# A change to a kernel

A Trainium2 kernel in raw Bass. Each change is traced through the code before it is run; then its result is given, and at the end why.

## The inputs

From the reference program:

~~~python
kernel_name = 'mk_flamingo_gated_d2_seqx_r4_c89df9'
~~~

The reference program's inputs, by name, type and shape:

~~~text
x: float32 [8, 112, 512]
ctx_512: float32 [8, 375, 128]
g_xattn: float32 [2]
g_ffn: float32 [2]
L0_xattn_Wq: float32 [2048, 512]
L0_xattn_w_kc_q: float32 [16, 128, 384]
L0_xattn_w_kc_kv: float32 [16, 128, 128]
L0_xattn_W_qr: float32 [16, 384, 64]
L0_xattn_W_kr: float32 [16, 128, 64]
L0_xattn_Wo: float32 [512, 2048]
L0_ffn_w1: float32 [2048, 512]
L0_ffn_b1: float32 [2048]
L0_ffn_w2: float32 [512, 2048]
L0_ffn_b2: float32 [512]
L1_xattn_Wq: float32 [2048, 512]
L1_xattn_w_kc_q: float32 [16, 128, 384]
L1_xattn_w_kc_kv: float32 [16, 128, 128]
L1_xattn_W_qr: float32 [16, 384, 64]
L1_xattn_W_kr: float32 [16, 128, 64]
L1_xattn_Wo: float32 [512, 2048]
L1_ffn_W0: float32 [2048, 512]
L1_ffn_bias0: float32 [2048]
L1_ffn_W1: float32 [512, 2048]
L1_ffn_bias1: float32 [512]
~~~

## The kernel

This version passes the check below. Parts that the changes do not touch are left out, as marked.

~~~python
from contextlib import ExitStack
import concourse.bass as bass
from concourse import mybir
ALU = mybir.AluOpType
ACT = mybir.ActivationFunctionType
AX_X = mybir.AxisListType.X
F32 = mybir.dt.float32
F16 = mybir.dt.float16
BF16 = mybir.dt.bfloat16
ds = bass.ds
P = 128
B, S, D = 8, 112, 512
L, DC = 375, 128
H, K, DCQ, R = 16, 128, 384, 64
F = 2048
T = B * S
NT = T // P
HALF = T // 2
LC, LP = 3, L // 3
LPAD = L + 1
DK = D // P
QK = DCQ // P
FK = F // P
PAIRS = H // 2
ABS_W = 512
N_ABS = 2 * D * F // (P * ABS_W)
WC = 4
W_SCALE = 64.0
M_SCALE = 1024.0
P_SCALE = 2.0 ** 14
KV_SCALE = 64.0
MAGIC = 1.5 * 2.0 ** 23
EPS = 1e-5
TURN, SCORES, EXPS, NORM = ("T",), ("X",), ("E",), ("N",)
def ropes(u, *blocks):
    return [("B", u, j) for j in blocks]
TENSOR = ([
# ... lines 38 to 55 left out
SCALAR = ([
# ... lines 57 to 74 left out
VECTOR = ([
# ... lines 76 to 93 left out
GPSIMD = ([
# ... lines 95 to 106 left out
MARKS = ("X", "T", "E", "N", "H", "L", "V")
SPLIT_KINDS = ("A", "C", "U", "M", "Q", "R")
def flamingo(nc, x_d, out_d, w, tab):
    with ExitStack() as ctx:
        def sb(name, shape, dt):
            return ctx.enter_context(nc.sbuf_tensor(name, shape, dt))
        def sem(name):
            return ctx.enter_context(nc.semaphore(name))
# ... lines 115 to 130 left out
        rinv = sb("rinv", [P, 2, 2], F32)
        SCRATCH = 17152
        arena = sb("arena", [P, 22528], F32)
        scratch = sb("scratch", [P, SCRATCH], F32)
# ... lines 135 to 195 left out
        ps = ctx.enter_context(nc.psum_tensor("ps", [P, 8, 512], F32))
# ... lines 197 to 208 left out
        s_gate = sem("gates_done")
        def load_pair(sp, layer, q, free=None):
            order = ("qr", "kcq", "wq") if layer == 1 or free is not None else ("wq", "kcq", "qr")
            for n in order + ("kckv", "wo"):
# ... lines 213 to 229 left out
            def __init__(self, tag):
                self.stat = sem(f"{tag}_stats")
                self.moments = sem(f"{tag}_moments")
                self.var = sem(f"{tag}_var_eps")
                self.rstd = sem(f"{tag}_rstd")
                self.normed = sem(f"{tag}_normed")
                self.turned = sem(f"{tag}_transposed")
                self.high = sem(f"{tag}_high")
                self.low = sem(f"{tag}_low")
# ... lines 239 to 242 left out
        def norm_stats(dve, m, t, x):
            nc.vector.bn_stats(n_st[:, t, :], x[:, t, :]).then_inc(m.stat, 1)
            dve.wait_ge(m.stat, t + 1)
            nc.vector.bn_aggr(n_mv[:, t, :], n_st[:, t, :]).then_inc(m.moments, 1)
            dve.wait_ge(m.moments, t + 1)
            nc.vector.tensor_scalar(n_ve[:, t:t + 1], n_mv[:, t, 1:2], EPS, None,
                                    ALU.add).then_inc(m.var, 1)
        def norm_rstd(pool, m, t):
            pool.wait_ge(m.var, t + 1)
            nc.gpsimd.tensor_tensor(n_rstd[:, t:t + 1], n_ve[:, t:t + 1], half_neg[:, 0:1],
                                    ALU.pow).then_inc(m.rstd, 1)
        def norm_apply(dve, m, t, x):
            dve.wait_ge(m.rstd, t + 1)
            if t >= 2:
                dve.wait_ge(m.turned, t - 1)
            nc.vector.tensor_scalar(xn_sb[:, t % 2, :], x[:, t, :], n_mv[:, t, 0:1],
                                    n_rstd[:, t:t + 1], ALU.subtract,
                                    ALU.mult).then_inc(m.normed, 1)
        def norm_turn(pe, m, t, bank, free, banks=1):
            pe.wait_ge(m.normed, t + 1)
            if t >= banks:
                pe.wait_ge(free, t + 1 - banks)
            for c in range(DK):
                last = nc.tensor.transpose(ps[:, bank, c * P:(c + 1) * P],
                                           xn_sb[:, t % 2, c * P:(c + 1) * P], eye)
            last.then_inc(m.turned, 1)
        def norm_high(act, m, t, bank):
            act.wait_ge(m.turned, t + 1)
            nc.scalar.activation(xnT[:, 0, :, t * P:(t + 1) * P],
                                 ps[:, bank, :].rearrange("p (c n) -> p c n", c=DK),
                                 ACT.Copy).then_inc(m.high, 1)
        def norm_low(dve, m, t, bank):
            dve.wait_ge(m.high, t + 1)
            nc.vector.tensor_tensor(xnT[:, 1, :, t * P:(t + 1) * P],
                                    ps[:, bank, :].rearrange("p (c n) -> p c n", c=DK),
                                    xnT[:, 0, :, t * P:(t + 1) * P],
                                    ALU.subtract).then_inc(m.low, 1)
        n0 = Norm("n0")
        s_const = sem("constants_made")
# ... lines 282 to 288 left out
        KV_ROWS = ((0, 112), (112, LP))
        def start_sync(sp):
            sp.dma_start(x_first[:, 0:3], xt_d[:, 0:3]).then_inc(s_x[0], 16)
            sp.dma_start(ident[:, :], tab["ident"]).then_inc(s_ident, 16)
            sp.dma_start(x_first[:, 3:NT], xt_d[:, 3:NT]).then_inc(s_x[1], 16)
            load_pair(sp, 0, 0)
# ... lines 295 to 307 left out
        def start_gpsimd(pool):
# ... lines 309 to 325 left out
            for b in range(0, B, 2):
                nc.gpsimd.tensor_tensor(kvn[0:LP, b:b + 2], kvn[0:LP, b:b + 2],
                                        kvt[0:LP, b:b + 2], ALU.add).then_inc(kv_roped, 1)
        def start_vector(dve):
            dve.wait_ge(s_x[0], 16)
# ... lines 331 to 344 left out
        def start_tensor(pe):
            pe.wait_ge(s_ident, 16)
            for t in range(NT):
                norm_turn(pe, n0, t, 6 + t % 2, n0.low, banks=2)
        def kv_turn(pe, b):
            pe.wait_ge(n0.low, NT)
            pe.wait_ge(kv_roped, b // 2 + 1)
            if b >= 2:
                pe.wait_ge(kv_low, b - 1)
            for c in range(LC):
                last = nc.tensor.transpose(ps[:, 6 + b % 2, c * LP:(c + 1) * LP],
                                           kvn[0:LP, b, c, :], ident[0:LP, 0:LP])
            last.then_inc(kv_turned, 1)
        def kv_halves(act, b):
            act.wait_ge(kv_turned, b + 1)
            nc.scalar.activation(kvT[:, 0, b * L:(b + 1) * L], ps[:, 6 + b % 2, 0:L],
                                 ACT.Copy).then_inc(kv_high, 1)
        def kvn_high(act, b):
            act.wait_ge(kv_roped, b // 2 + 1)
            nc.scalar.activation(kvn_hi[0:LP, b:b + 2], kvn[0:LP, b:b + 2], ACT.Copy,
                                 scale=KV_SCALE).then_inc(kvn_halved, 1)
        def kvn_low(dve, b):
            dve.wait_ge(kvn_halved, b // 2 + 1)
            nc.vector.scalar_tensor_tensor(
                kvn_lo[0:LP, b:b + 2].rearrange("p b c d -> p (b c d)"),
                kvn[0:LP, b:b + 2].rearrange("p b c d -> p (b c d)"), KV_SCALE,
                kvn_hi[0:LP, b:b + 2].rearrange("p b c d -> p (b c d)"),
                ALU.mult, ALU.subtract).then_inc(kvn_split, 1)
        def kv_lows(dve, b):
            dve.wait_ge(kv_high, b + 1)
            nc.vector.tensor_tensor(kvT[:, 1, b * L:(b + 1) * L], ps[:, 6 + b % 2, 0:L],
                                    kvT[:, 0, b * L:(b + 1) * L],
                                    ALU.subtract).then_inc(kv_low, 1)
        asum = stat[:, 216:248]
        w_absed = sem("ternary_weights_abs")
        abs_loaded = [sem(f"ternary_part_loaded{i}") for i in range(2)]
        def attention(layer):
            groups = [g for slot in TENSOR[layer] for g in slot if g[0] not in MARKS]
            order = [g for g in groups if g[0] not in ("S", "K")]
            NG = len(order)
            at = {g: i for i, g in enumerate(order)}
            bank_of = {g: 2 + i % 4 for i, g in enumerate(groups)}
            N_THIS = at["C" if layer == 0 else "Q", 1] + 1
# ... lines 388 to 390 left out
            NS = len(split_order)
# ... lines 392 to 417 left out
            def nth(q, per, k):
                return q * per + k + 1
            def nth_group(q, g):
                return nth(q, NG, at[g]) + (NG if g in this else 0)
            def nth_split(q, g):
                return nth(q, NS, split_at[g]) + (NS if g in this else 0)
            def batch(p, s, back):
                return (p, s - back) if s >= back else (p - 1, s - back + B)
            def is_batch(p):
                return not isinstance(p, int) or 0 <= p < PAIRS
            def first(p):
                return isinstance(p, int) and p < 0
            kv_behind = {5: (0, 1), 6: (2, 3, 4), 7: (5, 6, 7)}
            def runs(p, g):
                if g[0] == "S":
                    return is_batch(batch(p, g[1], 3)[0])
                return is_batch(pair_of(p, g))
            def pair_of(p, g):
                return p if g in this or (g[0] == "K" and g[1] >= 2) else p + 1
            def bank(p, g):
                return ps[:, bank_of[g], :]
            def sums_ps(s):
                return bank(0, ("S", s))[:, 0:2 * S].rearrange("p (h n) -> p h n", h=2)
# ... lines 441 to 462 left out
            def pieces(p, g):
                kind, n = g[0], g[1]
                src = bank(p, g)
                if kind == "A":
                    return src[:, 0:HALF], qhk_hi[:, n % 2, :], qhk_lo[:, n % 2, :], 1.0 / W_SCALE
                if kind in ("C", "Q"):
                    half = slice(n * B // 2, (n + 1) * B // 2)
                    return (src[:, 0:HALF].rearrange("p (b n) -> p b n", b=B // 2),
                            qr_hi[:, half, 0:S], qr_lo[:, half, 0:S], c_scale)
                if kind == "R":
                    return src[:, 0:2 * R], wkr_hi, wkr_lo, W_SCALE
                return src, mq_hi, mq_lo, M_SCALE
            with nc.Block() as block:
# ... lines 476 to 480 left out
                        def free(n):
                            if n == "qr":
                                sp.wait_ge(group_done, nth_group(q - 1, ("R", 0)))
                            elif n in ("kckv", "wo"):
                                sp.wait_ge(group_done, nth_group(q - 1, last_u))
                            elif layer == 0:
                                sp.wait_ge(split_lo, nth(q - 1, 2, 0 if n == "wq" else 1))
                            else:
                                sp.wait_ge(group_done,
                                           nth_group(q - 1, ("M" if n == "wq" else "W", 0)))
                        load_pair(sp, layer, q, free)
                @block.tensor
                def _(pe):
# ... lines 494 to 507 left out
                    def keys(p, g):
                        q, b = pair_of(p, g), g[1]
                        wait_bank(pe, p, g)
                        pe.wait_ge(group_out, nth_group(q, ("R", 0)))
                        if layer == 0 and first(p):
                            pe.wait_ge(kv_low, b + 1)
                        for i, (v, j) in enumerate(((wkr_hi, 0), (wkr_hi, 1), (wkr_lo, 0))):
                            last = nc.tensor.matmul(bank(p, g)[:, 0:L], v,
                                                    kvT[:, j, b * L:(b + 1) * L],
                                                    start=(i == 0), stop=(i == 2))
                        last.then_inc(k_done, 1)
                    def turn(p, s):
                        pe.wait_ge(prob_done, nth(p, B, s))
                        pe.wait_ge(turn_out, nth(p, B, s))
                        for c in range(LC):
                            for hh in range(2):
                                last = nc.tensor.transpose(
                                    turn_ps[0:LP, c, hh * S:(hh + 1) * S],
                                    prob[0:S, s % 2, hh, c * LP:(c + 1) * LP], ident[0:S, 0:S])
                        last.then_inc(turn_done, 1)
                    def weigh(it, slot):
                        p, s = batch(it, slot, 3)
                        pe.wait_ge(turn_out, nth(p, B, s) + 1)
                        if layer == 0 and isinstance(p, int) and p == 0:
                            pe.wait_ge(kvn_split, s // 2 + 1)
                        wait_bank(pe, it, ("S", slot))
                        for c in range(LC):
                            cols = slice(c * 2 * S, (c + 1) * 2 * S)
                            for i, (kv, pr) in enumerate(((kvn_hi, probT_hi), (kvn_hi, probT_lo),
                                                          (kvn_lo, probT_hi))):
                                last = nc.tensor.matmul(bank(it, ("S", slot))[:, 0:2 * S],
                                                        kv[0:LP, s, c, :],
                                                        pr[0:LP, s % 2, cols],
                                                        start=(c == 0 and i == 0),
                                                        stop=(c == LC - 1 and i == 2))
                        last.then_inc(sum_done, 1)
                    def three(out, lhs, rhs, chunks):
                        n = 0
                        for c in range(chunks):
                            for i, j in ((0, 0), (0, 1), (1, 0)):
                                last = nc.tensor.matmul(out, lhs[i](c), rhs[j](c), start=(n == 0),
                                                        stop=(n == 3 * chunks - 1))
                                n += 1
                        return last
                    def group(p, g):
# ... lines 553 to 556 left out
                        if kind == "K":
                            keys(p, g)
                            return
                        q, hh = pair_of(p, g), n % 2
                        out = bank(p, g)
                        wait_bank(pe, p, g)
                        if layer == 0 and first(p) and g == ("A", 0):
                            pe.wait_ge(n0.low, (HALF + P - 1) // P)
                        if kind == "A":
                            pe.wait_ge(split_lo, nth(q, 2, 0))
                            cols = slice((n // 2) * HALF, (n // 2 + 1) * HALF)
                            last = three(out[:, 0:HALF],
                                         [lambda c, v=v: v[:, c, hh * K:(hh + 1) * K]
                                          for v in (wq_hi, wq_lo)],
                                         [lambda c, i=i: xnT[:, i, c, cols] for i in range(2)], DK)
# ... lines 572 to 578 left out
                        if kind == "B":
# ... lines 580 to 582 left out
                            last = three(out[:, 0:HALF],
                                         [lambda c, v=v: v[:, hh, j * P:(j + 1) * P]
                                          for v in (kcq_hi, kcq_lo)],
                                         [lambda c, v=v: v[:, n % 2, :]
# ... lines 587 to 605 left out
                        if kind == "U":
                            pe.wait_ge(raw["kckv"], nth(q, 1, 0) * 16)
                            pe.wait_ge(raw["wo"], nth(q, 1, 0) * 16)
                            last = nc.tensor.matmul(out, raw_kckv[:, hh, :], raw_wo[:, hh, :],
                                                    start=True, stop=True)
                        if kind == "W":
# ... lines 612 to 632 left out
                    def iteration(p, slots=range(B)):
                        for s in slots:
                            for g in TENSOR[layer][s]:
                                if g[0] == "X":
                                    if is_batch(p):
                                        scores(p, s)
                                elif g[0] == "T":
                                    if is_batch(batch(p, s, 2)[0]):
                                        turn(*batch(p, s, 2))
                                elif g[0] not in MARKS and runs(p, g):
                                    group(p, g)
                            if layer == 0 and first(p):
                                for b in kv_behind.get(s, ()):
                                    kv_turn(pe, b)
                    if layer == 0:
                        start_tensor(pe)
                    pe.sem_inc(group_done, N_THIS)
                    pe.sem_inc(turn_done, 2)
                    pe.sem_inc(sum_done, 2)
                    iteration(-1)
                    pe.wait_ge(group_out, NG)
                    if layer == 0:
                        pe.wait_ge(kv_low, B)
                    iteration(0)
                    with pe.Fori(1, PAIRS - 1) as p:
                        iteration(p)
                    iteration(PAIRS - 1)
                    iteration(PAIRS, range(3))
                @block.scalar
                def _(act):
                    def exps(p, s):
                        act.wait_ge(max_done, nth(p, B, s))
                        act.wait_ge(turn_done, nth(p, B, s))
                        for hh in range(2):
                            last = nc.scalar.activation(
                                prob[0:S, s % 2, hh, :], scores_ps[0:S, hh, 0:L], ACT.Exp,
                                bias=mxn[0:S, s % 2, hh:hh + 1],
                                accum_out=rsum[0:S, s % 2, hh:hh + 1])
                        last.then_inc(exp_done, 1)
                    def turned_out(p, s):
                        act.wait_ge(turn_done, nth(p, B, s) + 2)
                        act.wait_ge(sum_done, nth(p, B, s))
                        nc.scalar.activation(
                            probT_hi[0:LP, s % 2, :].rearrange("p (c n) -> p c n", c=LC),
                            turn_ps[0:LP, :, 0:2 * S], ACT.Copy,
                            scale=P_SCALE).then_inc(turn_high, 1)
                    def sums_high(p, s, slot):
                        act.wait_ge(sum_done, nth(p, B, s) + 2)
                        nc.scalar.activation(ctx_hi[:, ds(2 * p, 2), s * S:(s + 1) * S],
                                             sums_ps(slot), ACT.Copy,
                                             scale=1.0 / (P_SCALE * KV_SCALE)).then_inc(sum_high, 1)
                    def keys_out(p, g):
                        q, b = pair_of(p, g), g[1]
                        act.wait_ge(k_done, nth(q, B, b))
                        if not (first(p) or (isinstance(q, int) and q == 0 and b < 2)):
                            act.wait_ge(k_ready, nth(q, B, b - 2))
                        nc.scalar.activation(kr[:, b % 2, 0:L], bank(p, g)[:, 0:L], ACT.Copy,
                                             scale=1.0 / W_SCALE).then_inc(k_out, 1)
                    def group_hi(p, g):
                        if g[0] == "S":
                            sums_high(*batch(p, g[1], 3), g[1])
                        if g[0] == "K":
                            keys_out(p, g)
                        if g[0] not in SPLIT_KINDS:
                            return
                        q = pair_of(p, g)
                        act.wait_ge(group_done, nth_group(q, g))
                        if g[0] == "U":
                            nc.scalar.activation(u_hi[:, ds(2 * q + g[1], 1), :],
                                                 bank(p, g)[:, None, :], ACT.Copy,
                                                 scale=W_SCALE).then_inc(group_high, 1)
                        else:
                            src, hi, _, scale = pieces(p, g)
                            nc.scalar.activation(hi, src, ACT.Copy, scale=scale)\
                                .then_inc(group_high, 1)
                    def weights_high(q, n):
                        name = ("wq", "kcq")[n]
                        act.wait_ge(raw[name], nth(q, 1, 0) * 16)
                        if not (isinstance(q, int) and q == 0):
                            act.wait_ge(group_done, nth_group(q - 1, (("A", 3), ("B", 3, 3))[n]))
                        if n == 0:
                            dst, src = wq_hi.rearrange("p c n -> p (c n)"), raw_wq
                        else:
                            dst, src = kcq_hi.rearrange("p c n -> p (c n)"), raw_kcq
                        nc.scalar.activation(dst, src, ACT.Copy,
                                             scale=W_SCALE).then_inc(split_hi, 1)
                    def iteration(p, slots=range(B)):
                        for s in slots:
                            for g in SCALAR[layer][s]:
                                if g[0] == "T":
                                    if is_batch(batch(p, s, 2)[0]):
                                        turned_out(*batch(p, s, 2))
                                elif g[0] == "E":
                                    if is_batch(p):
                                        exps(p, s)
                                elif g[0] == "H":
                                    if is_batch(p + 1):
                                        weights_high(p + 1, g[1])
                                elif g[0] == "V":
                                    if is_batch(p):
                                        absolute(p, g[1])
                                elif g[0] not in MARKS and runs(p, g):
                                    group_hi(p, g)
                            if layer == 0 and first(p):
                                for b in kv_behind.get(s, ()):
                                    kv_halves(act, b)
                                    if b % 2:
                                        kvn_high(act, b - 1)
                    def load_abs(p, i):
                        act.dma_start(wabs[:, i % 2:i % 2 + 1, :],
                                      w["w12"][ds(p, 1), :, i * ABS_W:(i + 1) * ABS_W]
                                      .rearrange("a p n -> p a n")).then_inc(abs_loaded[i % 2], 16)
                    def absolute(p, i):
                        if not (isinstance(p, int) and p == PAIRS - 1 and i == 3):
                            if not (isinstance(p, int) and p == 0 and i == 0):
                                act.wait_ge(w_absed, 4 * p + i)
                            load_abs(*((p, i + 1) if i < 3 else (p + 1, 0)))
                        act.wait_ge(abs_loaded[i % 2], 32 * p + 16 * (i // 2) + 16)
                        nc.scalar.activation(wabs[:, i % 2, :], wabs[:, i % 2, :], ACT.Abs,
                                             accum_out=asum[:, ds(4 * p + i, 1)])\
                            .then_inc(w_absed, 1)
# ... lines 754 to 767 left out
                def _(dve):
                    def maxima(p, s):
                        dve.wait_ge(scores_done, nth(p, B, s))
                        nc.vector.tensor_reduce(mxn[0:S, s % 2, :], scores_ps[0:S, :, 0:L],
                                                AX_X, ALU.max, negate=True).then_inc(max_done, 1)
                    def reciprocal(p, s):
                        dve.wait_ge(exp_done, nth(p, B, s) + 1)
                        nc.vector.reciprocal(rinv[0:S, s % 2, :],
                                             rsum[0:S, s % 2, :]).then_inc(recip_done, 1)
                    def sums_low(p, s, slot):
                        dve.wait_ge(sum_high, nth(p, B, s))
                        nc.vector.scalar_tensor_tensor(
                            ctx_lo[:, ds(2 * p, 2), s * S:(s + 1) * S], sums_ps(slot),
                            1.0 / (P_SCALE * KV_SCALE),
                            ctx_hi[:, ds(2 * p, 2), s * S:(s + 1) * S],
                            ALU.mult, ALU.subtract).then_inc(sum_out, 1)
                    def rope(p, q, g):
                        _, u, j = g
                        src = bank(p, g)[:, 0:HALF].rearrange("p (b n) -> p b n", b=B // 2)
                        for dst, t in (((roped[:, u % 2, 0], 0), (turned[:, 1], 4)),
                                       ((roped[:, u % 2, 1], 1), (turned[:, 0], 3)),
                                       ((roped[:, u % 2, 2], 2),),
                                       ((turned[:, 2], 5),))[j]:
                            last = nc.vector.tensor_tensor(
                                dst.rearrange("p (b n) -> p b n", b=B // 2), src,
                                ropeq[:, t:t + 1, :].to_broadcast([P, B // 2, S]), ALU.mult)
                        return last
                    def group_lo(p, g):
                        kind, n = g[0], g[1]
                        if kind == "S":
                            sums_low(*batch(p, n, 3), n)
                            return
                        if kind == "K":
                            return
                        q = pair_of(p, g)
                        if kind in SPLIT_KINDS:
                            dve.wait_ge(group_high, nth_split(q, g))
                            if kind == "U":
                                h = ds(2 * q + n, 1)
                                nc.vector.scalar_tensor_tensor(
                                    u_lo[:, h, :], bank(p, g)[:, None, :], W_SCALE, u_hi[:, h, :],
                                    ALU.mult, ALU.subtract).then_inc(group_out, 1)
                            else:
                                src, hi, lo, scale = pieces(p, g)
                                nc.vector.scalar_tensor_tensor(
                                    lo, src, scale, hi, ALU.mult,
                                    ALU.subtract).then_inc(group_out, 1)
                            return
                        dve.wait_ge(group_done, nth_group(q, g))
                        if kind == "G":
                            nc.vector.tensor_copy(wqr.rearrange("p c n -> p (c n)"),
                                                  bank(p, g)[:, 0:DCQ]).then_inc(group_out, 1)
                        if kind == "W":
                            nc.vector.tensor_copy(w_sb, bank(p, g)[:, 0:2 * R])\
                                .then_inc(group_out, 1)
                        if kind == "B":
                            if g[2] in (0, 3) and not (first(p) and n == 0):
                                dve.wait_ge(rope_add, nth(q, 8, 2 * (n - 1) + g[2] // 3))
                            rope(p, q, g).then_inc(group_out, 1)
                    def turned_low(p, s):
                        dve.wait_ge(turn_high, nth(p, B, s))
                        nc.vector.scalar_tensor_tensor(
                            probT_lo[0:LP, s % 2, :].rearrange("p (c n) -> p c n", c=LC),
                            turn_ps[0:LP, :, 0:2 * S], P_SCALE,
                            probT_hi[0:LP, s % 2, :].rearrange("p (c n) -> p c n", c=LC),
                            ALU.mult, ALU.subtract).then_inc(turn_out, 1)
                    def weights_low(q, n):
                        dve.wait_ge(split_hi, nth(q, 2, n))
                        hi, lo, src = ((wq_hi, wq_lo, raw_wq), (kcq_hi, kcq_lo, raw_kcq))[n]
                        nc.vector.scalar_tensor_tensor(
                            lo.rearrange("p c n -> p (c n)"), src, W_SCALE,
                            hi.rearrange("p c n -> p (c n)"), ALU.mult,
                            ALU.subtract).then_inc(split_lo, 1)
                    def iteration(p, slots=range(B)):
                        for s in slots:
                            for g in VECTOR[layer][s]:
                                if g[0] == "X":
                                    if is_batch(p):
                                        maxima(p, s)
                                elif g[0] == "T":
                                    if is_batch(batch(p, s, 2)[0]):
                                        turned_low(*batch(p, s, 2))
                                    if layer == 0 and isinstance(p, int) and p == 0 and s < B // 2:
                                        kvn_low(dve, 2 * s)
                                elif g[0] == "N":
                                    if is_batch(p):
                                        reciprocal(p, s)
                                elif g[0] == "L":
                                    if is_batch(p + 1):
                                        weights_low(p + 1, g[1])
                                elif g[0] not in MARKS and runs(p, g):
                                    group_lo(p, g)
                            if layer == 0 and first(p):
                                for b in kv_behind.get(s, ()):
                                    kv_lows(dve, b)
                    if layer == 0:
                        start_vector(dve)
                    dve.sem_inc(turn_out, 1)
                    dve.sem_inc(group_out, N_THIS)
                    iteration(-1)
                    iteration(0)
                    with dve.Fori(1, PAIRS - 1) as p:
                        iteration(p)
                    iteration(PAIRS - 1)
                    iteration(PAIRS, range(3))
                @block.gpsimd
                def _(pool):
                    def add(q, u, second):
                        pool.wait_ge(group_out, nth_group(q, ("B", u, 3 if second else 1)))
                        rows = slice(2, 3) if second else slice(0, 2)
                        nc.gpsimd.tensor_tensor(roped[:, u % 2, rows], roped[:, u % 2, rows],
                                                turned[:, rows], ALU.add).then_inc(rope_add, 1)
                    def keys_split(q, b):
                        pool.wait_ge(k_out, nth(q, B, b))
                        pool.sem_inc(taken, 1)
                        nc.gpsimd.tensor_copy(kr_hi[:, b % 2, 0:L], kr[:, b % 2, 0:L])\
                            .then_inc(k_high, 1)
                        pool.wait_ge(k_high, nth(q, B, b))
                        nc.gpsimd.tensor_tensor(kr_lo[:, b % 2, 0:L], kr[:, b % 2, 0:L],
                                                kr_hi[:, b % 2, 0:L],
                                                ALU.subtract).then_inc(k_ready, 1)
                    def normalise(p, s):
                        pool.wait_ge(recip_done, nth(p, B, s))
                        pool.sem_inc(taken, 1)
                        for hh in range(2):
                            last = nc.gpsimd.tensor_scalar(
                                prob[0:S, s % 2, hh, :], prob[0:S, s % 2, hh, :],
                                rinv[0:S, s % 2, hh:hh + 1], None, ALU.mult)
                        last.then_inc(prob_done, 1)
                    def iteration(p, slots=range(B)):
                        for s in slots:
                            for g in GPSIMD[layer][s]:
                                if g[0] == "N":
                                    if is_batch(p):
                                        normalise(p, s)
                                elif g[0] == "B" and runs(p, g):
                                    add(pair_of(p, g), g[1], g[2] == 3)
                                elif g[0] == "K" and runs(p, g):
                                    keys_split(pair_of(p, g), g[1])
                    if layer == 0:
                        start_gpsimd(pool)
                        pool.wait_ge(n0.turned, NT)
                    nc.gpsimd.memset(qr_hi[:, :, S:P], 0.0)
                    nc.gpsimd.memset(qr_lo[:, :, S:P], 0.0).then_inc(padded, 1)
                    iteration(-1)
                    iteration(0)
                    with pool.Fori(1, PAIRS - 1) as p:
                        iteration(p)
                    iteration(PAIRS - 1)
        f0_small = stat[:, 160:216].rearrange("p (a b) -> p a b", b=8)
        v1, r1, v2, r2, gs, m1, fac = [f0_small[:, i, 0:NT] for i in range(7)]
        nws = stat[:, 94:96]
        xq_early = xn_sb[:, :, :].rearrange("p a b -> p (a b)").bitcast(BF16)\
            .rearrange("p (t d) -> p t d", d=D)
        N_EARLY = 4
        f0_var = sem("f0_variances")
        f0_rstd1 = sem("f0_rstd1")
        f0_rstd2 = sem("f0_rstd2")
        xq_done = sem("f0_xq")
        def f0_rstd(pool, i, lo, hi):
            pool.wait_ge(f0_var, 2 * i + 1)
            nc.gpsimd.tensor_tensor(r1[:, lo:hi], v1[:, lo:hi], half_neg[:, lo:hi],
                                    ALU.pow).then_inc(f0_rstd1, 1)
            pool.wait_ge(f0_var, 2 * i + 2)
            nc.gpsimd.tensor_tensor(r2[:, lo:hi], v2[:, lo:hi], half_neg[:, lo:hi],
                                    ALU.pow).then_inc(f0_rstd2, 1)
        def f0_scales(dve, link, i, lo, hi):
            a, b, c, d, g, m_, f = [v[:, lo:hi] for v in (v1, r1, v2, r2, gs, m1, fac)]
            nc.vector.tensor_scalar(a, f0_mv[:, lo:hi, 1], EPS, None, ALU.add).then_inc(f0_var, 1)
            link(nc.vector.tensor_scalar(nws, wscale, -1.0 / 127.0, None, ALU.mult))
            dve.wait_ge(f0_rstd1, i + 1)
            link(nc.vector.tensor_tensor(c, b, b, ALU.mult))
            link(nc.vector.tensor_tensor(c, c, f0_mv[:, lo:hi, 1], ALU.mult))
            nc.vector.tensor_scalar(c, c, EPS, None, ALU.add).then_inc(f0_var, 1)
            dve.wait_ge(f0_rstd2, i + 1)
            link(nc.vector.tensor_tensor(d, b, d, ALU.mult))
            link(nc.vector.tensor_tensor(m_, f0_amax[:, lo:hi], d, ALU.mult))
            link(nc.vector.tensor_scalar(m_, m_, EPS, None, ALU.max))
            link(nc.vector.reciprocal(g, m_))
            link(nc.vector.scalar_tensor_tensor(g, g, 127.0, d, ALU.mult, ALU.mult))
            nc.vector.tensor_scalar(f, m_, nws[:, 0:1], None, ALU.mult)
        def f0_quantise(link, t, xq):
            link(nc.vector.tensor_scalar(xc[:, t, :], xc[:, t, :], gs[:, t:t + 1], MAGIC, ALU.mult,
                                         ALU.add))
            nc.vector.tensor_scalar(xq, xc[:, t, :], MAGIC, 127.0, ALU.subtract,
                                    ALU.min).then_inc(xq_done, 1)
        f0_mv = stat[:, 112:112 + 2 * NT].rearrange("p (t k) -> p t k", k=2)
        f0_amax = stat[:, 128:128 + NT]
        wscale = stat[:, 106:108]
        def out_projection(layer, x_from):
# ... lines 958 to 966 left out
            chain = sem(f"{tag}_chain")
            m = Norm(f"n{layer + 1}o") if layer == 1 else None
            asum2 = stat[:, 104:106]
            thr = stat[:, 108:110]
            nthr = stat[:, 110:112]
            with nc.Block() as block:
                @block.sync
                def _(sp):
                    sp.dma_start(x_sb, x_from).then_inc(x_in, 16)
                    if layer == 0:
                        for n in range(2 * WC):
                            if n >= 2:
                                sp.wait_ge(wused, n - 1)
                            sp.dma_start(wraw[:, n % 2, :], w["w12"][n]).then_inc(wload[n % 2], 16)
                    else:
                        for n in range(WC):
                            if n >= 2:
                                sp.wait_ge(wused, n - 1)
                            sp.dma_start(wraw[:, n % 2, :], w["W0"][n]).then_inc(wload[n % 2], 16)
                @block.tensor
                def _(pe):
                    def tile(t, b):
                        for h in range(H):
                            for i, (a, c) in enumerate(((ctx_hi, u_hi), (ctx_hi, u_lo),
                                                        (ctx_lo, u_hi))):
                                last = nc.tensor.matmul(ps[:, b, :], a[:, h, ds(t * P, P)],
                                                        c[:, h, :], start=(h == 0 and i == 0),
                                                        stop=(h == H - 1 and i == 2))
                        last.then_inc(done, 1)
# ... lines 996 to 1016 left out
                def _(pool):
                    if layer == 1:
                        for t in range(NT):
                            norm_rstd(pool, m, t)
                    else:
                        f0_rstd(pool, 0, 0, NT - 1)
                @block.vector
                def _(dve):
                    n_chain = [0]
                    def link(ins):
                        n_chain[0] += 1
                        ins.then_inc(chain, 1)
                        dve.wait_ge(chain, n_chain[0])
                    def add(t):
# ... lines 1031 to 1042 left out
                        link(nc.vector.tensor_scalar(xc[:, t, :], x_sb[:, t, :], f0_mv[:, t, 0:1],
                                                     None, ALU.subtract))
                        link(nc.vector.tensor_reduce(f0_amax[:, t:t + 1], xc[:, t, :], AX_X,
                                                     ALU.max, apply_absolute_value=True))
                    def ternary(n):
                        g, c = n // WC, n % WC
                        dve.wait_ge(wload[n % 2], 16 * (n // 2 + 1))
                        if n >= 1:
                            dve.wait_ge(wused, n)
                        nc.vector.tensor_scalar(junk[:, 0, :], wraw[:, n % 2, :], thr[:, g:g + 1],
                                                None, ALU.is_gt).then_inc(high, 1)
                        dve.wait_ge(high, n + 1)
                        nc.vector.scalar_tensor_tensor(wtern[g][:, c, :], wraw[:, n % 2, :],
                                                       nthr[:, g:g + 1], junk[:, 0, :], ALU.is_lt,
                                                       ALU.subtract).then_inc(wused, 1)
                    def low_half(c):
                        dve.wait_ge(high, c + 1)
                        nc.vector.scalar_tensor_tensor(wsplit_lo[:, c, :], wraw[:, c % 2, :],
                                                       W_SCALE, wsplit_hi[:, c, :], ALU.mult,
                                                       ALU.subtract).then_inc(wused, 1)
                    if layer == 0:
                        dve.wait_ge(w_absed, N_ABS)
# ... lines 1065 to 1089 left out
                def _(act):
                    if layer == 1:
                        for c in range(WC):
                            act.wait_ge(wload[c % 2], 16 * (c // 2 + 1))
                            nc.scalar.activation(wsplit_hi[:, c, :], wraw[:, c % 2, :], ACT.Copy,
                                                 scale=W_SCALE).then_inc(high, 1)
                        for t in range(NT):
                            norm_high(act, m, t, 4 + t % 2)
        def ffn0():
# ... lines 1099 to 1107 left out
            def xq(t):
                return xq_early[:, t, :] if t < N_EARLY else xq_late[:, t - N_EARLY, :]
            SUM, SQUARES, VEPS, RSTD, NMEAN, AMAX, MAXN, RECIP, QSCALE, FACTOR = range(10)
# ... lines 1111 to 1134 left out
            with nc.Block() as block:
                @block.sync
                def _(sp):
                    sp.dma_start(b1, w["b1"].to_broadcast([P, F])).then_inc(s_b1, 16)
                    sp.dma_start(b2, w["b2"].to_broadcast([P, D])).then_inc(s_b2, 16)
                    load_pair(sp, 1, 0)
                    for t in range(NT):
                        sp.wait_ge(xout, t + 1)
                        sp.dma_start(tab["x_mid"][:, t, :], x_sb[:, t, :]).then_inc(kept, 16)
                    sp.wait_ge(kept, 16 * NT)
# ... lines 1145 to 1151 left out
                    def quantise(t):
                        pool.wait_ge(h_var, t + 1)
                        nc.gpsimd.tensor_tensor(sc[:, t, RSTD:RSTD + 1], sc[:, t, VEPS:VEPS + 1],
                                                half_neg[:, 0:1], ALU.pow).then_inc(hrstd, 1)
                        pool.wait_ge(hscale, t + 1)
                        nc.gpsimd.tensor_scalar(h_sb[:, t % 3, :], h_sb[:, t % 3, :],
                                                sc[:, t, QSCALE:QSCALE + 1], MAGIC, ALU.mult,
                                                ALU.add).then_inc(shifted, 1)
# ... lines 1160 to 1168 left out
                def _(dve):
                    n_chain = [0]
                    def link(ins):
                        n_chain[0] += 1
                        ins.then_inc(chain, 1)
                        dve.wait_ge(chain, n_chain[0])
                    def front(t):
                        if t >= 3:
                            dve.wait_ge(hq_done, t - 2)
                        for n in range(4):
                            dve.wait_ge(up_done, 4 * t + n + 1)
                            nc.vector.scalar_tensor_tensor(
                                h_sb[:, t % 3, n * 512:(n + 1) * 512], ps[:, n, :],
                                fac[:, t:t + 1], b1[:, n * 512:(n + 1) * 512], ALU.mult,
                                ALU.add).then_inc(h_done, 1)
                    def mean(t):
                        s = sc[:, t, :]
                        dve.wait_ge(gelu_done, t + 1)
                        nc.vector.tensor_scalar(s[:, NMEAN:NMEAN + 1], s[:, SUM:SUM + 1], -1.0 / F,
                                                None, ALU.mult).then_inc(h_mean, 1)
                    def scale(t):
                        s = sc[:, t, :]
                        dve.wait_ge(squared, t + 1)
# ... lines 1192 to 1206 left out
                    def rounded(t):
                        dve.wait_ge(shifted, t + 1)
                        if t >= 2:
                            dve.wait_ge(hqT_ps, t - 1)
                        nc.vector.tensor_scalar(hq[:, t % 2, :], h_sb[:, t % 3, :], MAGIC, 127.0,
                                                ALU.subtract, ALU.min).then_inc(hq_done, 1)
                    def finish(t):
                        dve.wait_ge(down_done, t + 1)
                        dve.wait_ge(xb_done, t + 1)
                        nc.vector.scalar_tensor_tensor(x_sb[:, t, :], ps[:, 7, :],
                                                       sc[:, t, FACTOR:FACTOR + 1], x_sb[:, t, :],
                                                       ALU.mult, ALU.add).then_inc(xout, 1)
                        dve.wait_ge(xout, t + 1)
                        norm_stats(dve, m, t, x_sb)
# ... lines 1221 to 1242 left out
                    def turn_x(t):
                        pe.wait_ge(xq_done, t + 1)
                        if t >= 1:
                            pe.wait_ge(xqT_sb, t)
                        for c in range(DK):
                            at = 4 * 1024 + c * P
                            last = nc.tensor.transpose(psb[:, at:at + P],
                                                       xq(t)[:, c * P:(c + 1) * P], identb[:, :])
                        last.then_inc(xqT_ps, 1)
                    def up(t):
                        pe.wait_ge(xqT_sb, t + 1)
                        for n in range(4):
                            if t >= 1:
                                pe.wait_ge(h_done, 4 * t - 3 + n)
                            for c in range(DK):
                                last = nc.tensor.matmul(ps[:, n, :], xqT[:, t % 2, c, :],
                                                        wtern[0][:, c, n * 512:(n + 1) * 512],
                                                        start=(c == 0), stop=(c == DK - 1))
                            last.then_inc(up_done, 1)
                    def turn_h(t):
                        pe.wait_ge(hq_done, t + 1)
                        if t >= 1:
                            pe.wait_ge(hqT_sb, t)
                        for c in range(FK):
                            at = 5 * 1024 + c * P
                            last = nc.tensor.transpose(psb[:, at:at + P],
                                                       hq[:, t % 2, c * P:(c + 1) * P],
                                                       identb[:, :])
                        last.then_inc(hqT_ps, 1)
                    def down(t):
                        pe.wait_ge(hqT_sb, t + 1)
                        if t >= 1:
                            pe.wait_ge(xout, t)
                        for c in range(FK):
                            last = nc.tensor.matmul(ps[:, 7, :], hqT[:, t % 2, c, :],
                                                    wtern[1][:, c // 4,
                                                             (c % 4) * 512:(c % 4 + 1) * 512],
                                                    start=(c == 0), stop=(c == FK - 1))
                        last.then_inc(down_done, 1)
# ... lines 1282 to 1297 left out
                def _(act):
                    act.preload_act_table(ACT.Gelu)
                    def xqT_out(t):
                        act.wait_ge(xqT_ps, t + 1)
                        nc.scalar.activation(xqT[:, t % 2].rearrange("p c n -> p (c n)"),
                                             psb[:, 4 * 1024:4 * 1024 + D],
                                             ACT.Copy).then_inc(xqT_sb, 1)
                    xqT_out(0)
                    xqT_out(1)
                    for k in range(NT + 5):
# ... lines 1308 to 1325 left out
                        if 0 <= k - 2 < NT:
# ... lines 1327 to 1330 left out
                            nc.scalar.activation(hqT[:, t % 2].rearrange("p c n -> p (c n)"),
                                                 psb[:, 5 * 1024:5 * 1024 + F],
                                                 ACT.Copy).then_inc(hqT_sb, 1)
                        if 0 <= k - 5 < NT:
                            norm_high(act, m, k - 5, 4)
        def ffn1():
# ... lines 1337 to 1351 left out
            with nc.Block() as block:
                @block.sync
                def _(sp):
                    sp.dma_start(b1, w["bias1"].to_broadcast([P, D])).then_inc(b_loaded, 16)
                    for n in range(WC):
                        if n >= 2:
                            sp.wait_ge(w_used, n - 1)
                        sp.dma_start(wraw[:, n % 2, :], w["W1"][n]).then_inc(w_loaded[n % 2], 16)
                    for t in range(NT):
                        sp.wait_ge(x_done, t + 1)
                        sp.dma_start(out_t[:, t, :], x_sb[:, t, :]).then_inc(stored, 16)
                    sp.wait_ge(stored, 16 * NT)
                @block.tensor
                def _(pe):
                    def up(j, f, bank, n):
                        pe.wait_ge(gelu_done, n + 1)
                        for c in range(DK):
                            for i, v in enumerate((wsplit_hi, wsplit_lo)):
                                last = nc.tensor.matmul(ps[:, bank, 0:HALF],
                                                        v[:, c, ds(f * P, P)],
                                                        xnT[:, 0, c, j * HALF:(j + 1) * HALF],
                                                        start=(c == 0 and i == 0),
                                                        stop=(c == DK - 1 and i == 1))
                        last.then_inc(up_done, 1)
                    def down(t, bank):
                        pe.wait_ge(rounded, t + 1)
                        for c in range(FK):
                            cols = slice((c % 4) * 512, (c % 4 + 1) * 512)
                            for i, v in enumerate((w1_hi, w1_lo)):
                                last = nc.tensor.matmul(ps[:, bank, :], dT[:, c, ds(t * P, P)],
                                                        v[:, c // 4, cols],
                                                        start=(c == 0 and i == 0),
                                                        stop=(c == FK - 1 and i == 1))
                        last.then_inc(down_done, 1)
# ... lines 1386 to 1396 left out
                def _(act):
# ... lines 1398 to 1400 left out
                    def gelu(j, f, bank):
                        act.wait_ge(up_done, j * FK + f + 1)
                        nc.scalar.activation(dT[:, ds(f, 1), j * HALF:(j + 1) * HALF],
                                             ps[:, bank:bank + 1, 0:HALF], ACT.Gelu,
                                             bias=bias0[:, ds(f, 1)],
                                             scale=1.0 / W_SCALE).then_inc(gelu_done, 1)
                    with act.Fori(0, FK // 8) as g:
                        for i in range(8):
                            gelu(0, 8 * g + i, i % 4)
                            if i % 4 == 0:
                                act.wait_ge(w_loaded[i // 4], 16 * g + 16)
                                nc.scalar.activation(w1_hi[:, ds(2 * g + i // 4, 1), :],
                                                     wraw[:, i // 4:i // 4 + 1, :], ACT.Copy,
                                                     scale=W_SCALE).then_inc(high, 1)
                    with act.Fori(0, FK // 4) as g:
                        for i in range(4):
                            gelu(1, 4 * g + i, i)
                @block.vector
                def _(dve):
                    dve.sem_inc(rounded, 2)
                    for c in range(WC):
                        dve.wait_ge(high, c + 1)
                        nc.vector.scalar_tensor_tensor(w1_lo[:, c, :], wraw[:, c % 2, :], W_SCALE,
                                                       w1_hi[:, c, :], ALU.mult,
                                                       ALU.subtract).then_inc(w_used, 1)
                    dve.wait_ge(b_loaded, 16)
                    for t in range(NT):
# ... lines 1428 to 1443 left out
def kernel(**inputs):
# ... lines 1445 to 1482 left out
    def table(length, dim):
        inv = (np.float32(1.0) / np.float32(10000.0) ** (np.arange(0, dim, 2, dtype=np.float32)
                                                         / np.float32(dim))).astype(np.float32)
        f = np.arange(length, dtype=np.float32)[:, None] * inv[None, :]
        sign = np.where(np.arange(dim) < dim // 2, -1, 1).astype(np.float32)
        return np.repeat(np.cos(f), 2, axis=1), np.repeat(np.sin(f), 2, axis=1) * sign
# ... lines 1489 to 1495 left out
    def dram(name, a):
        return nc.dram_tensor(name, a.shape, mybir.dt.from_np(a.dtype), kind="ExternalInput").ap()
    w = {k: dram("in_" + k, a) for k, a in arrays.items()}
    tab = {k: dram("const_" + k, a.astype(np.float32)) for k, a in const.items()}
    tab["x_mid"] = nc.dram_tensor("x_mid", (P, NT, D), F32).ap()
    out = nc.dram_tensor("out", (B, S, D), F32, kind="ExternalOutput").ap()
# ... lines 1502 to 1507 left out
~~~

## The check

Each version is built for the chip and then run in the instruction-level simulator with its race detector on. The run must end, and the outputs must be finite and agree with the reference within bounds. A version can fail by a data race, a semaphore race, a deadlock, NaN or inf, wrong values, a read of memory that it has not written, or a refusal by the build. The simulator fills memory that was never written with NaN and refuses most reads of bytes that still belong to an earlier tile.

## Change 1, to the kernel above

~~~diff
--- before.py
+++ after.py
@@ -892,7 +892,7 @@
                         for hh in range(2):
                             last = nc.gpsimd.tensor_scalar(
                                 prob[0:S, s % 2, hh, :], prob[0:S, s % 2, hh, :],
-                                rinv[0:S, s % 2, hh:hh + 1], None, ALU.mult)
+                                rinv[0:S, s % 2, hh:hh + 1], P_SCALE, ALU.mult, ALU.mult)
                         last.then_inc(prob_done, 1)
                     def iteration(p, slots=range(B)):
                         for s in slots:
~~~

### Trace

1. The diff has one hunk, inside `normalise(p, s)` on GpSimd. The `tensor_scalar` over `prob[0:S, s % 2, hh, :]` had one scalar, `rinv[0:S, s % 2, hh:hh + 1]`, with `ALU.mult` and `None` for the second. Now the second scalar is the immediate `P_SCALE` with a second `ALU.mult`. Output, input, slots, `recip_done`, `taken` and `prob_done` stay as they were. No bank, shape or index changes.

2. Is the new operand form legal on this engine? `prob` and `rinv` are SBUF tensors; `rinv` comes from `sb("rinv", [P, 2, 2], F32)`. The printed `quantise` issues the same form on GpSimd: pointer scalar `sc[:, t, QSCALE:QSCALE + 1]`, immediate `MAGIC`, `ALU.mult`, `ALU.add`. Only the second op differs, and `mult` is already used as the first. No PSUM operand enters. The build has no printed reason to refuse.

3. Does any ordering change? Before the op: `pool.wait_ge(recip_done, nth(p, B, s))`. After it: `last.then_inc(prob_done, 1)`, met by `turn` with `pe.wait_ge(prob_done, nth(p, B, s))`. The first trip p=0, s=0 waits `recip_done` >= 1 and brings `prob_done` to 1, which `turn` awaits as 1. A middle trip p=3, s=5 uses 3*8+5+1 = 30 on both. The last, p=7, s=7, uses 64. The instruction count is still two per call and the increment sits on the second. An immediate reads no memory, so no new race, hang or unwritten read arises here.

4. What value does `prob` now hold? `exps` writes exp(score − max) in (0, 1] with `accum_out=rsum`; `reciprocal` makes 1/rsum. The old product was a probability p in [0, 1]. The new product is p · 2^14, at most 16384. Both are ordinary values if `prob` is fp32; its declaration is among the omitted lines. The identity `ident` used by the transpose leaves the size unchanged.

5. Was the factor taken off downstream in exchange? `turned_out` is untouched: `nc.scalar.activation(probT_hi..., turn_ps[0:LP, :, 0:2 * S], ACT.Copy, scale=P_SCALE)`. `turned_low` still uses `turn_ps..., P_SCALE, probT_hi..., ALU.mult, ALU.subtract`. So the halves now represent p · 2^14 · 2^14 = p · 2^28. The factor is applied twice.

6. Does a later line divide twice? `sums_high` has `scale=1.0 / (P_SCALE * KV_SCALE)`, and `sums_low` uses the same constant. That removes 2^14 · 64 once. Even with unlimited range, `ctx_hi` plus `ctx_lo` would be 2^14 times too large. Nothing normalises afterwards among the printed lines between these and the `out_projection` matmuls. The result is therefore wrong at the least.

7. Finite or not? The declaration of `probT_hi` is left out, so its dtype must be inferred. The file defines `F16` beside `BF16`. The hi/lo split with power-of-two lifts (64, 1024, 2^14) fits fp16: old p · 2^14 is at most 16384, under fp16's maximum of 65504, and small probabilities are lifted out of its subnormals. A bf16 half would need no lift. With fp16, p · 2^28 passes 65504 once p > 2.44e-4. Each row has L = 375 probabilities summing to 1, so its largest is at least 1/375 = 2.67e-3, giving about 716,000. Every row overflows somewhere, at the very first batch p=0, s=0.

8. What follows an overflow? `probT_hi` holds +inf there. `turned_low` computes finite − inf = −inf into `probT_lo`. `weigh` accumulates `(kvn_hi, probT_hi)`, `(kvn_hi, probT_lo)` and `(kvn_lo, probT_hi)` in one group. In that group, k · (+inf) and k · (−inf) meet and give NaN. `sums_high` copies NaN into `ctx_hi`, which feeds the projection. If the cast clamped instead of overflowing, values would be finite and wrong; the Trainium skill does not say which the ScalarE output cast does.

9. Could layer 1 or other users of `prob` differ? The same `attention(layer)` body serves both layers, so both carry the factor. The only printed consumer of normalised `prob` is `turn`.

10. Weighing: ordering and legality are unaffected, and the doubled scale is certain on every schedule. The first visible sign should be inf in `probT_hi`, then NaN in the weighted sums; finite wrong values, were the halves a wide-range type, come second. Forecast: failure by inf or NaN.

Verdict before the run: it produces NaN or inf (chance of passing: 2 in 100).

### Result

The version produced NaN or inf.

~~~text
NonfiniteError: scratch has 82307 nonfinite elements, 97.98452380952381%
~~~

## Trying a fix

Steps 5, 7 and 8 found it. The 82307 nonfinite elements at 97.98% imply 84000 inspected, exactly LP × 3 × 2S = 125 × 672, one slot of `probT_hi` or `probT_lo`, likely inside `scratch`. `turned_out` and `turned_low` must both drop `P_SCALE`, since `normalise` now supplies it.

~~~diff
--- before.py
+++ after.py
@@ -676,5 +676,5 @@
                             probT_hi[0:LP, s % 2, :].rearrange("p (c n) -> p c n", c=LC),
                             turn_ps[0:LP, :, 0:2 * S], ACT.Copy,
-                            scale=P_SCALE).then_inc(turn_high, 1)
+                            scale=1.0).then_inc(turn_high, 1)
                     def sums_high(p, s, slot):
                         act.wait_ge(sum_done, nth(p, B, s) + 2)
@@ -829,5 +829,5 @@
                         nc.vector.scalar_tensor_tensor(
                             probT_lo[0:LP, s % 2, :].rearrange("p (c n) -> p c n", c=LC),
-                            turn_ps[0:LP, :, 0:2 * S], P_SCALE,
+                            turn_ps[0:LP, :, 0:2 * S], 1.0,
                             probT_hi[0:LP, s % 2, :].rearrange("p (c n) -> p c n", c=LC),
                             ALU.mult, ALU.subtract).then_inc(turn_out, 1)
~~~

The halves again represent p · 2^14, at most about 16384, and `sums_high` and `sums_low` remove that factor once. Multiplying by a power of two commutes with fp32 rounding here, so the values should match the passing kernel. Instruction counts, semaphores and slots stay unchanged. The remaining risk is the left-out dtype of `prob`, likely fp32, and a build objection to the two-op form on GpSimd, which `quantise` already uses. Chance of passing: 96 in 100.

The patched version passed the check.

The run confirms that one lift suffices and that GpSimd takes the two-op form; nothing was run on a chip. The patch cures the fault and keeps the whole change. Neither hunk was tested alone. 84000 is also 112 · 2 · 375, one slot of `prob` with both heads, but each printed `exps` and `normalise` instruction covers one head, 42000 elements, while `turned_out` and `turned_low` each write 84000. `prob`'s dtype and the place inside `scratch` were guesses at left-out lines.

## Why change 1 failed

A value that carries a power-of-two scale has to meet one division for each lift, and at every stage it has to fit the type that stores it. Before the change, `normalise` left p at most 1, the single lift kept the halves at 16384 or below, and `sums_high` and `sums_low` removed it once. After it, `turned_out` lifts a value already lifted, so the largest entry of each row is at least 2^28 / 375, past fp16's 65504; that the halves are fp16 is inferred, as their declaration is left out. A chip would be harmed: by the arithmetic the result is 2^14 times too large even without overflow (not run).

The trace in hindsight. The forecast was right. Steps 5 and 7 decided it and hold. Recounted: 3*8+5+1 = 30 and 7*8+7+1 = 64 hold, the threshold is 2.44e-4, and 2^28 / 375 is about 715,800, matching "about 716,000". Step 7 rested on a guess at the left-out dtype, and step 8 left open whether the cast clamps; the report shows that values did not stay finite in the simulator, and tells nothing of the cast on a chip. Step 4's doubt about the dtype of `prob` is not settled by name. The patched version keeps the new `tensor_scalar` operand and passes, which settles step 2 for the build and the simulator.

To carry over. When a power-of-two scale is moved into an earlier instruction, check that every later lift of the same value is removed or met by a division of its own, and that the product still fits the narrow type of the split halves.
